# A change to a kernel

A Trainium2 kernel in raw Bass. Each change is traced through the code before it is run; then its result is given, and at the end why.

## The inputs

From the reference program:

~~~python
kernel_name = 'mk_gnn_resnorm_d4_gnn_r8_45e8c2'
~~~

The reference program's inputs, by name, type and shape:

~~~text
x: float32 [6250, 128]
src: int32 [206250]
dst: int32 [206250]
edge_type_8: int32 [206250]
edge_weight1: float32 [206250, 1]
node_vec1: float32 [6250, 1]
L0_gnn_W1: float32 [128, 128]
L0_gnn_b1: float32 [128]
L0_gnn_W2: float32 [128, 128]
L0_gnn_b2: float32 [128]
L0_gnn_eps: float32 [1]
L0_gnn_gamma: float32 [128]
L0_gnn_beta: float32 [128]
L1_gnn_bn0_gamma: float32 [128]
L1_gnn_bn0_beta: float32 [128]
L1_gnn_W1: float32 [128, 128]
L1_gnn_b1: float32 [128]
L1_gnn_bn1_gamma: float32 [128]
L1_gnn_bn1_beta: float32 [128]
L1_gnn_W2: float32 [128, 128]
L1_gnn_b2: float32 [128]
L1_gnn_bn2_gamma: float32 [128]
L1_gnn_bn2_beta: float32 [128]
L2_gnn_W1: float32 [8, 128, 128]
L2_gnn_root1: float32 [128, 128]
L2_gnn_b1: float32 [128]
L2_gnn_W2: float32 [8, 128, 128]
L2_gnn_root2: float32 [128, 128]
L2_gnn_b2: float32 [128]
L2_gnn_W3: float32 [8, 128, 128]
L2_gnn_root3: float32 [128, 128]
L2_gnn_b3: float32 [128]
L2_gnn_res_w: float32 [128, 128]
L2_gnn_res_b: float32 [128]
L3_gnn_W_lin: float32 [128, 128]
L3_gnn_a: float32 [256]
L3_gnn_gamma: float32 [128]
L3_gnn_beta: float32 [128]
~~~

## The kernel

This version passes the check below. Parts that the changes do not touch are left out, as marked.

~~~python
import concourse.bass as bass
from concourse import mybir
from contextlib import ExitStack
F32 = mybir.dt.float32
I32 = mybir.dt.int32
U32 = mybir.dt.uint32
ALU = mybir.AluOpType
ACT = mybir.ActivationFunctionType
AX = mybir.AxisListType
P = 128
N, E, D, REL = 6250, 206250, 128, 8
TILES = -(-N // P)
NPAD = TILES * P
LAST = N - (TILES - 1) * P
UNROLL = 16
HALF = UNROLL // 2
COLS = -(-E // (P * UNROLL)) * UNROLL
LASTCOLS = E - (P - 1) * COLS
CHUNKS = -(-(E // P + TILES) // UNROLL) * UNROLL
TURNS = CHUNKS // UNROLL
WIDE = CHUNKS * 4
ACCW = NPAD + P
PER = CHUNKS // P
PSLOTS = 2
ROW = D + 2
# ... lines 26 to 31 stand in the diff
class Stage(ExitStack):
    number = 0
    def __init__(self, nc):
        super().__init__()
        self.nc, self.own = nc, []
        Stage.number += 1
    def sem(self, name):
        self.own.append(self.nc.alloc_semaphore(f"{name}_{Stage.number}"))
        return self.own[-1]
    def sems(self, *names):
        return [self.sem(name) for name in names]
    def __exit__(self, *failure):
        super().__exit__(*failure)
        if self.own:
            self.nc.clear_and_free_semaphores(self.own)
            self.nc.all_engine_barrier()
class Memory:
    def __init__(self, nc, cs):
# ... lines 50 to 56 stand in the diff
        self.tile_of = sb("tile_of", [1, CHUNKS], I32)
        self.iota = sb("iota", [P, P])
        self.part = sb("part", [P, 1])
# ... lines 60 to 67 stand in the diff
        self.eps = self.small[:, 511:512]
        self.rows = sb("rows", [P, UNROLL, ROW])
        self.hot = sb("hot", [P, UNROLL, P])
        self.idx = sb("idx", [P, UNROLL], I32)
        self.recs = sb("recs", [P, UNROLL, 4])
        self.psum = [cs.enter_context(nc.psum_tensor(f"ps{i}", [P, 512], F32)) for i in range(8)]
        self.gathered = [cs.enter_context(nc.semaphore(f"gathered{u}")) for u in range(UNROLL)]
        self.gathered_to = 0
        self.written = [cs.enter_context(nc.semaphore(f"written{h}")) for h in range(2)]
        self.records = nc.dram_tensor("records", [CHUNKS * P + COLS, 4], F32, kind="Internal").ap()
        self.map = nc.dram_tensor("map", [CHUNKS], I32, kind="Internal").ap()
        self.edge_row = sb("edge_row", [P, CHUNKS], I32)
        self.edge_norm = sb("edge_norm", [P, CHUNKS])
        self.turned = sb("turned", [P, 2, P])
        self.kind = sb("kind", [P, PSLOTS, REL])
        self.count = sb("count", [P, (TILES + 1) * REL])
        self.dinv = sb("dinv", [P, TILES + 1])
        self.weights = sb("weights", [P, REL * D])
# ... lines 86 to 92 stand in the diff
        made = cs.sem("made")
        block = cs.enter_context(nc.Block())
        @block.gpsimd
        def _(pool):
            pool.iota(m.iota[:, :], [[1, P]], base=0, channel_multiplier=0, allow_small_or_imprecise_dtypes=True)
            pool.iota(m.part[:, :], [[0, 1]], base=0, channel_multiplier=1, allow_small_or_imprecise_dtypes=True)
            pool.memset(m.eps, LN_EPS)
            pool.memset(m.mean[:, :], 1.0 / D)
            pool.memset(m.ones[:, :], 1.0).then_inc(made, 1)
            pool.wait_ge(made, 1)
            pool.affine_select(out=m.ident[:, :], in_=m.ones[:, :], compare_op=ALU.is_equal, fill=0.0,
                               base=0, pattern=[[-1, P]], channel_multiplier=1)
            pool.affine_select(out=m.before[:, :], in_=m.ones[:, :], compare_op=ALU.is_gt, fill=0.0,
                               base=0, pattern=[[1, P]], channel_multiplier=-1)
def load_edges(nc, m, src, dst, etype, weight):
    raw = [m.big[0][:, k * COLS:(k + 1) * COLS] for k in range(4)]
    src_i, dst_i, type_i = (r.bitcast(I32) for r in raw[:3])
    rec = m.big[1][:, 0:4 * COLS].rearrange("p (c f) -> p c f", f=4)
    bin_f = m.big[2][:, 0:COLS]
    bin_i = m.big[3][:, 0:COLS].bitcast(I32)
    place_i = m.big[3][:, COLS:2 * COLS].bitcast(I32)
    with Stage(nc) as cs:
        blank, loaded, split, built, stored = cs.sems("blank", "loaded", "split", "built", "stored")
        block = cs.enter_context(nc.Block())
        @block.sync
        def _(sp):
            sp.wait_ge(blank, 4)
            for t, f in ((dst_i, dst), (src_i, src), (type_i, etype), (raw[3], weight)):
                for a, b in ((0, 112), (112, P - 1)):
                    sp.dma_start(t[a:b, :], f[a * COLS:b * COLS].rearrange("(p c) -> p c", c=COLS)).then_inc(loaded, 16)
                sp.dma_start(t[P - 1:P, 0:LASTCOLS],
                             f[(P - 1) * COLS:E].rearrange("(p c) -> p c", p=1)).then_inc(loaded, 16)
            sp.wait_ge(built, 2)
            sp.dma_start(m.records[0:CHUNKS * P, :].rearrange("(p c) f -> p (c f)", p=P), m.big[4][:, :]).then_inc(stored, 16)
            sp.wait_ge(stored, 16)
        @block.gpsimd
        def _(pool):
            empty = m.big[4][:, :].rearrange("p (c f) -> p c f", f=4)
            pool.memset(empty[:, :, :], 0.0).then_inc(built, 1)
            pool.wait_ge(built, 1)
            pool.memset(empty[:, :, 1], -1.0).then_inc(built, 1)
        @block.vector
        def _(dve):
# ... lines 136 to 138 left out
            dve.memset(raw[3][:, LASTCOLS:COLS], 0.0).then_inc(blank, 1)
            dve.wait_ge(loaded, 16 * 12)
# ... lines 141 to 148 left out
def sort_edges(nc, m):
# ... lines 150 to 153 left out
    slot = m.big[3][:, 0:COLS]
# ... lines 155 to 159 left out
    rec = m.big[1][:, 0:4 * COLS].rearrange("p (c f) -> p c f", f=4)
    total = m.small[:, 0:TILES]
    first = m.small[:, 64:64 + TILES]
# ... lines 163 to 171 left out
    with Stage(nc) as cs:
        made, counted, summed, step, mapped, map_out, map_in = cs.sems("made", "counted", "summed", "step", "mapped", "map_out", "map_in")
        block = cs.enter_context(nc.Block())
        @block.gpsimd
        def _(pool):
            pool.iota(bin_no, [[1, TILES]], base=0, channel_multiplier=0, allow_small_or_imprecise_dtypes=True).then_inc(made, 1)
            pool.iota(chunk_no, [[1, PER]], base=0, channel_multiplier=PER, allow_small_or_imprecise_dtypes=True).then_inc(made, 1)
            pool.iota(behind, [[1, COLS]], base=CHUNKS * P, channel_multiplier=0, allow_small_or_imprecise_dtypes=True).then_inc(made, 1)
            pool.memset(one, 1.0).then_inc(made, 1)
        @block.tensor
        def _(pe):
            pe.wait_ge(counted, TILES)
            pe.matmul(before_ps, m.before[:, :], total, start=True, stop=True).then_inc(summed, 1)
            pe.matmul(total_ps, m.ones[:, :], total, start=True, stop=True).then_inc(summed, 1)
        @block.vector
        def _(dve):
            steps = [0]
# ... lines 189 to 233 left out
        def _(sp):
            sp.wait_ge(mapped, 1)
            sp.dma_start(m.map.rearrange("(p c) -> p c", p=P), map_i).then_inc(map_out, 16)
            sp.wait_ge(map_out, 16)
            sp.dma_start(m.tile_of[0:1, :], m.map.rearrange("(p c) -> p c", p=1)).then_inc(map_in, 16)
            sp.wait_ge(map_in, 16)
    with Stage(nc) as cs:
        staged, begun = cs.sems("staged", "begun")
        written = m.written
        block = cs.enter_context(nc.Block())
        @block.scalar
        def _(act):
            def stage(i, h):
                act.copy(m.idx[:, h * HALF:(h + 1) * HALF], row_i[:, bass.ds(i * UNROLL + h * HALF, HALF)]).then_inc(staged, 1)
                act.copy(m.recs[:, h * HALF:(h + 1) * HALF, :], rec[:, bass.ds(i * UNROLL + h * HALF, HALF), :]).then_inc(staged, 1)
            stage(0, 0)
            stage(0, 1)
            with act.Fori(1, COLS // UNROLL) as i:
                for h in range(2):
                    act.wait_ge(written[h], 16 * HALF * i)
                    stage(i, h)
            for h in range(2):
                act.wait_ge(written[h], 16 * HALF * (COLS // UNROLL))
        @block.gpsimd
        def _(pool):
            with pool.Fori(0, COLS // UNROLL) as i:
                for h in range(2):
                    pool.wait_ge(staged, 4 * i + 2 * h + 2)
                    pool.sem_inc(begun, 1)
                    for u in range(h * HALF, (h + 1) * HALF):
                        pool.indirect_dma_start(m.records, bass.IndirectOffsetOnAxis(ap=m.idx[:, u:u + 1].bitcast(U32), axis=0),
                                                m.recs[:, u, :], None).then_inc(written[h], 16)
    with Stage(nc) as cs:
        back = cs.sem("back")
        block = cs.enter_context(nc.Block())
        rec = m.big[0][:, :].rearrange("p (c f) -> p c f", f=4)
        @block.sync
        def _(sp):
            sp.dma_start(m.big[0][:, :], m.records[0:CHUNKS * P, :].rearrange("(p c) f -> p (c f)", p=P)).then_inc(back, 16)
# ... lines 273 to 279 stand in the diff
            act.wait_ge(back, 16)
            act.copy(m.edge_type[:, :], rec[:, :, 2])
            act.copy(m.edge_w[:, :], rec[:, :, 3])
    with Stage(nc) as cs:
        done = cs.sem("done")
        block = cs.enter_context(nc.Block())
# ... lines 286 to 292 stand in the diff
            dve.tensor_copy(m.edge_row[:, :], row_f)
def gather_sum(nc, m, table, rows_of, acc, weight=None, scale_rows=None, count=False, norm=False):
    with Stage(nc) as cs:
        staged, begun, ready, product, added = cs.sems("staged", "begun", "ready", "product", "added")
        scaled, counted, typed, turned, copied, looked, found, mine = cs.sems("scaled", "counted", "typed", "turned", "copied", "looked", "found", "mine")
        gathered, before = m.gathered, m.gathered_to
        m.gathered_to += 16 * TURNS
        block = cs.enter_context(nc.Block())
        side = m.psum[4:4 + PSLOTS]
        turn_ps = m.psum[6:8]
        @block.scalar
        def _(act):
            with act.Fori(0, TURNS) as i:
                for u in range(UNROLL):
                    if u % HALF == 0:
                        act.wait_ge(product, i * UNROLL + u + HALF)
                        act.copy(m.idx[:, u:u + HALF], rows_of[:, bass.ds(i * UNROLL + u, HALF)]).then_inc(staged, 1)
                    if scale_rows is not None:
                        act.wait_ge(gathered[u], before + 16 * (i + 1))
                        act.activation(m.rows[:, u, 0:D], m.rows[:, u, 0:D], ACT.Copy,
                                       scale=scale_rows[:, bass.ds(i * UNROLL + u, 1)]).then_inc(scaled, 1)
                    if norm:
                        act.wait_ge(turned, i * UNROLL + u + 1)
                        act.wait_ge(looked, i * UNROLL + u + 1)
                        act.copy(m.turned[:, u % 2, :], turn_ps[u % 2][:, 0:P]).then_inc(copied, 1)
        @block.gpsimd
        def _(pool):
            with pool.Fori(0, TURNS) as i:
                for h in range(2):
                    pool.wait_ge(staged, 2 * i + h + 1)
                    pool.sem_inc(begun, 1)
                    for u in range(h * HALF, (h + 1) * HALF):
                        pool.indirect_dma_start(m.rows[:, u, 0:D], None, table,
                                                bass.IndirectOffsetOnAxis(ap=m.idx[:, u:u + 1].bitcast(U32), axis=0),
                                                ).then_inc(gathered[u], 16)
        @block.tensor
        def _(pe):
            pe.sem_inc(product, UNROLL)
            pe.sem_inc(added, PSLOTS)
            pe.sem_inc(counted, PSLOTS)
            pe.sem_inc(looked, 2)
            pe.sem_inc(found, PSLOTS)
            pe.sem_inc(copied, 2)
            with pe.Fori(0, TURNS) as i:
                if norm:
                    _, tiles = nc.values_load_multi_w_load_instructions(
                        m.tile_of[0:1, bass.ds(i * UNROLL, UNROLL)], engines=[pe.engine], min_val=0, max_val=TILES,
                        skip_runtime_bounds_check_because="a chunk's tile counts bins, of which there are TILES")
                def look_up(u):
                    pe.wait_ge(copied, 2 + i * UNROLL + u + 1)
                    pe.wait_ge(found, i * UNROLL + u + 1)
# ... lines 344 to 365 left out
        def _(dve):
            with dve.Fori(0, TURNS) as i:
                _, tiles = nc.values_load_multi_w_load_instructions(
                    m.tile_of[0:1, bass.ds(i * UNROLL, UNROLL)], engines=[dve.engine], min_val=0, max_val=TILES,
                    skip_runtime_bounds_check_because="a chunk's tile counts bins, of which there are TILES")
                def add(u):
# ... lines 372 to 376 left out
                    if count:
                        dve.wait_ge(mine, i * UNROLL + u + 1)
                        dve.wait_ge(counted, PSLOTS + i * UNROLL + u)
                        at = m.count[:, bass.ds(tiles[u] * REL, REL)]
# ... lines 381 to 383 left out
                    at = acc[:, bass.ds(tiles[u] * P, P)]
# ... lines 385 to 403 left out
def linear(nc, m, w, x, out, func=ACT.Identity, bias=0.0, times=None):
    with Stage(nc) as cs:
        product, taken = cs.sems("product", "taken")
        block = cs.enter_context(nc.Block())
        @block.tensor
        def _(pe):
            pe.sem_inc(taken, 2)
            with pe.Fori(0, BLKS // 2) as j:
                for k in range(2):
                    pe.wait_ge(taken, 2 * j + k + 1)
                    pe.matmul(m.psum[k][:, 0:BLK], w, x[:, bass.ds((2 * j + k) * BLK, BLK)],
                              start=True, stop=True).then_inc(product, 1)
        @block.scalar
        def _(act):
            with act.Fori(0, BLKS // 2) as j:
                for k in range(2):
                    act.wait_ge(product, 2 * j + k + 1)
                    act.activation(out[:, bass.ds((2 * j + k) * BLK, BLK)], m.psum[k][:, 0:BLK], func,
                                   bias=bias).then_inc(taken, 1)
        if times is not None:
            @block.vector
            def _(dve):
                with dve.Fori(0, BLKS // 2) as j:
                    for k in range(2):
                        dve.wait_ge(taken, 2 * j + k + 3)
                        at = out[:, bass.ds((2 * j + k) * BLK, BLK)]
                        dve.tensor_tensor(at, at, times[:, bass.ds((2 * j + k) * BLK, BLK)], ALU.mult)
SETS = 4
def write_table(nc, m, x, width, stage, store, scale=None):
    step = min(width, 512)
    banks = width // step
    with Stage(nc) as cs:
        held, product, taken = cs.sems("held", "product", "taken")
        stored = [cs.sem(f"stored{k}") for k in range(SETS)]
        block = cs.enter_context(nc.Block())
        turns = TILES // SETS
        assert turns * SETS + 1 == TILES
        @block.vector
        def _(dve):
            def tile(j, k):
                dve.wait_ge(product, (j * SETS + k + 1) * banks)
                dve.tensor_copy(m.hot[:, k, :], x[:, bass.ds((j * SETS + k) * P, P)]).then_inc(held, 1)
            dve.sem_inc(product, SETS * banks)
            with dve.Fori(0, turns) as j:
                for k in range(SETS):
                    tile(j, k)
            tile(turns, 0)
# ... lines 451 to 490 left out
def batch_norm(nc, m, x, out, gamma, beta, func=ACT.Identity):
# ... lines 492 to 495 left out
    mv, std, rstd, scale, shift = (m.bnc[:, 6 * parts + o:6 * parts + o + n] for o, n in ((0, 2), (2, 1), (3, 1), (4, 1), (5, 1)))
    with Stage(nc) as cs:
        step, rooted, ready = cs.sems("step", "rooted", "ready")
        block = cs.enter_context(nc.Block())
# ... lines 500 to 514 left out
        def _(act):
            act.wait_ge(step, parts + 1)
            act.activation(std, mv[:, 1:2], ACT.Sqrt, bias=m.eps).then_inc(rooted, 1)
            act.wait_ge(ready, 1)
            act.activation(out[:, 0:NPAD], x[:, 0:NPAD], func, bias=shift, scale=scale)
def combine(nc, m, parts):
    with Stage(nc) as cs:
        step = cs.sem("step")
        block = cs.enter_context(nc.Block())
        @block.vector
        def _(dve):
            for n, (out, in0, scalar, in1, op0, op1) in enumerate(parts):
                if n:
                    dve.wait_ge(step, n)
                dve.scalar_tensor_tensor(out, in0, scalar, in1, op0, op1).then_inc(step, 1)
def layer_norm(nc, m, x, out, tmp):
    with Stage(nc) as cs:
        mean, centred, squared, var, rooted, inverse, done = cs.sems("mean", "centred", "squared", "var", "rooted", "inverse", "done")
        block = cs.enter_context(nc.Block())
        sq = [tmp[:, k * BLK:(k + 1) * BLK] for k in range(2)]
        std = [tmp[:, (2 + k) * BLK:(3 + k) * BLK] for k in range(2)]
        at = lambda a, j, k: a[:, bass.ds((2 * j + k) * BLK, BLK)]
# ... lines 537 to 571 left out
def turn_tiles(nc, m, source, target):
    with Stage(nc) as cs:
        held, turned, taken = cs.sems("held", "turned", "taken")
        block = cs.enter_context(nc.Block())
# ... lines 576 to 578 left out
        def _(dve):
            dve.sem_inc(turned, group)
            with dve.Fori(0, group) as j:
                for k in range(group):
                    dve.wait_ge(turned, j * group + k + 1)
                    dve.tensor_copy(m.hot[:, k, :], source[:, bass.ds((j * group + k) * P, P)]).then_inc(held, 1)
        @block.tensor
        def _(pe):
            pe.sem_inc(taken, group)
            with pe.Fori(0, group) as j:
                for k in range(group):
                    pe.wait_ge(held, j * group + k + 1)
                    pe.wait_ge(taken, j * group + k + 1)
                    pe.transpose(m.psum[k][:, 0:P], m.hot[:, k, :], m.ident[:, :]).then_inc(turned, 1)
        @block.scalar
        def _(act):
            with act.Fori(0, group) as j:
                for k in range(group):
                    act.wait_ge(turned, group + j * group + k + 1)
                    act.copy(target[:, bass.ds((j * group + k) * P, P)], m.psum[k][:, 0:P]).then_inc(taken, 1)
def load_vectors(nc, m, a):
    with Stage(nc) as cs:
        clear, loaded, done = cs.sems("clear", "loaded", "done")
        block = cs.enter_context(nc.Block())
# ... lines 603 to 606 left out
        def _(dve):
            dve.memset(x_rows[:, full, :], 0.0).then_inc(clear, 1)
            dve.wait_ge(loaded, 16 * (len(VECTORS) + 1))
            dve.tensor_scalar(m.one_eps, m.one_eps, 1.0, None, ALU.add)
        @block.sync
        def _(sp):
            with nc.allow_non_contiguous_dma("a word to a partition"):
                for n, name in enumerate(VECTORS):
                    sp.dma_start(m.par[:, n:n + 1], a[name].rearrange("(p o) -> p o", o=1)).then_inc(loaded, 16)
                sp.dma_start(m.one_eps, a["L0_gnn_eps"].rearrange("(p o) -> p o", o=1).to_broadcast([P, 1])).then_inc(loaded, 16)
            sp.dma_start(x_rows[:, 0:full, :], a["x"][0:full * P, :].rearrange("(t p) d -> p t d", p=P)).then_inc(done, 16)
            sp.wait_ge(clear, 1)
            sp.dma_start(x_rows[0:LAST, full, :], a["x"][full * P:N, :]).then_inc(done, 16)
            sp.wait_ge(done, 32)
def load(nc, m, pairs, zero=()):
    with Stage(nc) as cs:
        loaded = cs.sem("loaded")
        block = cs.enter_context(nc.Block())
        @block.sync
        def _(sp):
            for out, in_ in pairs:
                sp.dma_start(out, in_).then_inc(loaded, 16)
            if pairs:
                sp.wait_ge(loaded, 16 * len(pairs))
        if zero:
            @block.vector
            def _(dve):
                for z in zero:
                    dve.memset(z, 0.0)
def degrees(nc, m, wide):
    with Stage(nc) as cs:
        step, rooted, spread, product, taken = cs.sems("step", "rooted", "spread", "product", "taken")
        block = cs.enter_context(nc.Block())
# ... lines 640 to 658 left out
        def _(act):
            act.wait_ge(step, 1)
            act.activation(m.dinv[:, :], m.dinv[:, :], ACT.Sqrt, bias=1.0).then_inc(rooted, 1)
            with act.Fori(0, group) as j:
                for k in range(group):
                    act.wait_ge(product, group + j * group + k + 1)
                    act.copy(wide[:, bass.ds((j * group + k) * P, P)], m.psum[k][:, 0:P]).then_inc(taken, 1)
        @block.tensor
        def _(pe):
            pe.sem_inc(taken, group)
            with pe.Fori(0, group) as j:
                for k in range(group):
                    pe.wait_ge(spread, j * group + k + 1)
                    pe.wait_ge(taken, j * group + k + 1)
                    pe.matmul(m.psum[k][:, 0:P], m.ones[:, :], m.hot[:, k, :], start=True, stop=True).then_inc(product, 1)
def attention_table(nc, m, x, stage, target_score):
    turns = TILES // SETS
    a_source, a_target = m.weights[:, 2 * D:3 * D], m.weights[:, 3 * D:4 * D]
    with Stage(nc) as cs:
        held, product, taken, scored = cs.sems("held", "product", "taken", "scored")
        stored = [cs.sem(f"stored{k}") for k in range(SETS)]
        block = cs.enter_context(nc.Block())
        @block.vector
        def _(dve):
            def hold(j, k):
                dve.wait_ge(product, j * SETS + k + 1)
                dve.tensor_copy(m.hot[:, k, :], x[:, bass.ds((j * SETS + k) * P, P)]).then_inc(held, 1)
            def score(j, k):
                dve.wait_ge(taken, SETS + j * SETS + k + 1)
                dve.scalar_tensor_tensor(m.hot[:, SETS + k, :], stage(k)[:, 0:D], 1.0, a_source, ALU.mult, ALU.mult,
                                         accum_out=stage(k)[:, D:D + 1]).then_inc(scored, 1)
                dve.scalar_tensor_tensor(m.hot[:, 2 * SETS + k, :], stage(k)[:, 0:D], 1.0, a_target, ALU.mult, ALU.mult,
                                         accum_out=target_score[:, bass.ds(j * SETS + k, 1)]).then_inc(scored, 1)
            dve.sem_inc(product, SETS)
            with dve.Fori(0, turns) as j:
# ... lines 694 to 697 left out
                dve.wait_ge(scored, 2 * SETS * (j + 1))
# ... lines 699 to 701 left out
        def _(pe):
            def tile(j, k):
                pe.wait_ge(held, j * SETS + k + 1)
                pe.wait_ge(taken, j * SETS + k + 1)
                pe.matmul(m.psum[k][:, 0:D], m.hot[:, k, :], m.weights[:, D:2 * D], start=True, stop=True).then_inc(product, 1)
            pe.sem_inc(taken, SETS)
# ... lines 708 to 711 left out
        @block.scalar
        def _(act):
            def tile(j, k):
                act.wait_ge(product, SETS + j * SETS + k + 1)
                act.copy(stage(k)[:, 0:D], m.psum[k][:, 0:D]).then_inc(taken, 1)
            for k in range(SETS):
                tile(0, k)
            with act.Fori(1, turns) as j:
                for k in range(SETS):
                    act.wait_ge(stored[k], 16 * j)
                    tile(j, k)
            act.wait_ge(stored[0], 16 * turns)
            tile(turns, 0)
        @block.sync
        def _(sp):
            def tile(j, k):
                sp.wait_ge(scored, 2 * (j * SETS + k + 1))
                sp.dma_start(m.att_table[bass.ds((j * SETS + k) * P, P), :], stage(k)).then_inc(stored[k], 16)
            with sp.Fori(0, turns) as j:
                for k in range(SETS):
                    tile(j, k)
            tile(turns, 0)
# ... lines 734 to 916 stand in the diff
        @block.tensor
        def _(pe):
            pe.transpose(m.psum[0][:, 0:D], W[:, 0:D], m.ident[:, :]).then_inc(turned, 1)
        @block.scalar
        def _(act):
            act.wait_ge(turned, 1)
# ... lines 923 to 943 stand in the diff
    shape = [P, TILES, D]
    view = lambda b: b.rearrange("p (t d) -> p t d", d=D)
    sums = acc[:, 0:TILES * ROW].rearrange("p (t r) -> p t r", r=ROW)
    x, y, tmp = view(x), view(y), view(tmp)
    z, mean, var = (m.small[:, 128 + 64 * n:128 + 64 * n + TILES] for n in range(3))
    gamma, beta = m.weights[:, 4 * D:5 * D], m.weights[:, 5 * D:6 * D]
    per_node = lambda v: v.unsqueeze(2).to_broadcast(shape)
    per_feature = lambda v: v.unsqueeze(1).to_broadcast(shape)
    with Stage(nc) as cs:
        step, asked, rooted, stored = cs.sems("step", "asked", "rooted", "stored")
        block = cs.enter_context(nc.Block())
        @block.vector
        def _(dve):
            steps = [0]
            def then(ins):
                steps[0] += 1
                ins.then_inc(step, 1)
                dve.wait_ge(step, steps[0])
            def norm(turn):
                then(dve.tensor_reduce(mean, y, AX.X, ALU.add))
                then(dve.tensor_scalar(mean, mean, 1.0 / D, None, ALU.mult))
                then(dve.tensor_tensor(y, y, per_node(mean), ALU.subtract))
                then(dve.tensor_tensor(tmp, y, y, ALU.mult))
                then(dve.tensor_reduce(var, tmp, AX.X, ALU.add))
                dve.tensor_scalar(var, var, 1.0 / D, None, ALU.mult).then_inc(asked, 1)
                dve.wait_ge(rooted, turn)
# ... lines 970 to 980 left out
            dve.tensor_tensor(y, y, per_node(var), ALU.mult).then_inc(asked, 1)
        @block.scalar
        def _(act):
            for turn in (1, 2):
                act.wait_ge(asked, turn)
                act.activation(var, var, ACT.Sqrt, bias=m.eps).then_inc(rooted, 1)
        @block.sync
        def _(sp):
            full = TILES - 1
            sp.wait_ge(asked, 3)
            sp.dma_start(out[0:full * P, :].rearrange("(t p) d -> p t d", p=P), y[:, 0:full, :]).then_inc(stored, 16)
            sp.dma_start(out[full * P:N, :], y[0:LAST, full, :]).then_inc(stored, 16)
            sp.wait_ge(stored, 32)
# ... lines 994 to 996 left out
def build(nc, a, out):
    with ExitStack() as cs:
        m = Memory(nc, cs)
        vec = {name: m.par[:, n:n + 1] for n, name in enumerate(VECTORS)}
        B = [b[:, 0:NPAD] for b in m.big]
# ... lines 1002 to 1008 left out
        load(nc, m, [(W[:, 0:D], a["L0_gnn_W1"]), (W[:, D:2 * D], a["L0_gnn_W2"]),
                     (B[4][:, 0:N], a["node_vec1"].rearrange("n o -> o n").to_broadcast([P, N]))],
             zero=[acc_whole, m.count[:, :], B[4][:, N:NPAD]])
# ... lines 1012 to 1052 left out
        block = cs.enter_context(nc.Block())
        @block.scalar
        def _(act):
            act.activation(out, x, ACT.Relu, bias=bias)
# ... lines 1057 to 1071 left out
~~~

## The check

Each version is built for the chip and then run in the instruction-level simulator with its race detector on. The run must end, and the outputs must be finite and agree with the reference within bounds. A version can fail by a data race, a semaphore race, a deadlock, NaN or inf, wrong values, a read of memory that it has not written, or a refusal by the build. The simulator fills memory that was never written with NaN and refuses most reads of bytes that still belong to an earlier tile. The race detector takes semaphore waits and drains, with what follows from them, as order. Queue order serves between TensorE's matmuls and transposes, except in the row-tile case below; on another engine it does not order a compute instruction's write after an earlier compute instruction's read, whatever the distance. It also counts as data races, when nothing orders them, two engines on one PSUM bank and 32-partition quadrant, reads included; two matmuls from different row tiles of one tiling mode into one bank and quadrant; and two Pool instructions in which different Q7 cores both read or both write the same 16 partitions, the cores being counted from each operand's start partition. A wait on an engine's compute instruction covers its earlier compute instructions. Most reads of SBUF or PSUM bytes last written under another tensor's name are refused, padding included.

## Change 1, to the kernel above

~~~diff
--- before.py
+++ after.py
@@ -26,6 +26,7 @@
 LN_EPS = 1e-5
 LEAK = 0.2
 LOW = -3.0e38
+FLOOR = -1.0e30
 BLK = 448
 BLKS = NPAD // BLK
 assert BLKS * BLK == NPAD and BLKS % 2 == 0
@@ -50,7 +51,7 @@
         def sb(name, shape, dt=F32):
             return cs.enter_context(nc.sbuf_tensor(name, shape, dt))
         self.big = [sb(f"big{i}", [P, WIDE]) for i in range(5)]
-        self.edge_src = sb("edge_src", [P, CHUNKS], I32)
+        self.edge_src = sb("edge_src", [P, CHUNKS + HALF], I32)
         self.edge_dst = sb("edge_dst", [P, CHUNKS])
         self.edge_type = sb("edge_type", [P, CHUNKS])
         self.edge_w = sb("edge_w", [P, CHUNKS])
@@ -60,8 +61,7 @@
         self.ident = sb("ident", [P, P])
         self.before = sb("before", [P, P])
         self.ones = sb("ones", [P, P])
-        self.shifted = sb("shifted", [P, 2, P])
-        self.seen = sb("seen", [P, HALF, 2])
+        self.target_score = sb("target_score", [P, TILES + 1])[:, :]
         self.mean = sb("mean", [P, P])
         self.small = sb("small", [P, 512])
         self.one_eps = self.small[:, 510:511]
@@ -86,7 +86,6 @@
         self.par = sb("par", [P, 24])
         self.bnc = sb("bnc", [P, 25 * 6 + 8])
         self.att_table = nc.dram_tensor("att_table", [NPAD, ROW], F32, kind="Internal").ap()
-        self.att_rows = nc.dram_tensor("att_rows", [2 * TURNS, P, HALF * ROW], F32, kind="Internal").ap()
         self.table = nc.dram_tensor("table", [REL * NPAD, D], F32, kind="Internal").ap()
 def make_constants(nc, m):
     with Stage(nc) as cs:
@@ -273,7 +272,8 @@
         @block.vector
         def _(dve):
             dve.wait_ge(back, 16)
-            dve.tensor_copy(m.edge_src[:, :], rec[:, :, 0].bitcast(I32))
+            dve.memset(m.edge_src[:, CHUNKS:], 0)
+            dve.tensor_copy(m.edge_src[:, 0:CHUNKS], rec[:, :, 0].bitcast(I32))
             dve.tensor_copy(m.edge_dst[:, :], rec[:, :, 1])
         @block.scalar
         def _(act):
@@ -286,7 +286,7 @@
         src_f, row_f = m.big[1][:, 0:CHUNKS], m.big[1][:, CHUNKS:2 * CHUNKS]
         @block.vector
         def _(dve):
-            dve.tensor_copy(src_f, m.edge_src[:, :]).then_inc(done, 1)
+            dve.tensor_copy(src_f, m.edge_src[:, 0:CHUNKS]).then_inc(done, 1)
             dve.wait_ge(done, 1)
             dve.scalar_tensor_tensor(row_f, m.edge_type[:, :], float(NPAD), src_f, ALU.mult, ALU.add).then_inc(done, 1)
             dve.wait_ge(done, 2)
@@ -734,183 +734,159 @@
             sp.wait_ge(stored[0], 16 * (turns + 1))
             for k in range(1, SETS):
                 sp.wait_ge(stored[k], 16 * turns)
-def gather_max(nc, m, top):
-    with Stage(nc) as cs:
-        staged, begun, ready, shifted, turned, found, top_of = cs.sems(
-            "staged", "begun", "ready", "shifted", "turned", "found", "top_of")
-        kept = [cs.sem(f"kept{h}") for h in range(2)]
+def wait(engine, sem, count):
+    if not isinstance(count, int) or count > 0:
+        engine.wait_ge(sem, count)
+def attend(nc, m, acc, neg_target, neg_max):
+    QUARTER = UNROLL // 4
+    with Stage(nc) as cs:
+        (staged, begun, marked, lifted, turned, summed, scored, lowest, new_max, grown, kept, powered, shrunk, back, weights,
+         product, added) = cs.sems("staged", "begun", "marked", "lifted", "turned", "summed", "scored", "lowest", "new_max", "grown",
+                                   "kept", "powered", "shrunk", "back", "weights", "product", "added")
         gathered, before = m.gathered, m.gathered_to
         m.gathered_to += 16 * TURNS
         block = cs.enter_context(nc.Block())
-        turn_ps = m.psum[0:2]
-        @block.scalar
-        def _(act):
-            def stage(i, h):
-                act.copy(m.idx[:, h * HALF:(h + 1) * HALF], m.edge_src[:, bass.ds(i * UNROLL + h * HALF, HALF)]).then_inc(staged, 1)
-            def shift(i, u):
-                act.wait_ge(ready, i * UNROLL + u + 1)
-                act.wait_ge(gathered[u], before + 16 * (i + 1))
-                act.wait_ge(turned, i * UNROLL + u + 1)
-                act.activation(m.shifted[:, u % 2, :], m.hot[:, u, :], ACT.Identity, bias=m.rows[:, u, D:D + 1]).then_inc(shifted, 1)
-            stage(0, 0)
-            stage(0, 1)
-            with act.Fori(0, TURNS - 1) as i:
-                for h in range(2):
-                    for u in range(h * HALF, (h + 1) * HALF):
-                        shift(i, u)
-                    act.wait_ge(kept[h], 16 * (i + 1))
-                    act.wait_ge(shifted, i * UNROLL + (h + 1) * HALF)
-                    stage(i + 1, h)
+        mark = m.hot[:, 0:2, :]
+        lift = m.hot[:, 2:4, :]
+        score = m.hot[:, 4:6, :]
+        power = m.hot[:, 6:8, :]
+        weight = m.hot[:, 8:10, :]
+        both = m.hot[:, 10:12, :]
+        turn_ps, back_ps, sums = m.psum[0:2], m.psum[2:4], m.psum[4:6]
+        low = m.small[:, 480:482]
+        neg = m.small[:, 482:484]
+        drop = m.small[:, 484:486]
+        factor = m.small[:, 486:490]
+        def tiles_of(engine, first, n):
+            _, tiles = nc.values_load_multi_w_load_instructions(
+                m.tile_of[0:1, bass.ds(first, n)], engines=[engine.engine], min_val=0, max_val=TILES,
+                skip_runtime_bounds_check_because="a chunk's tile counts bins, of which there are TILES")
+            return tiles
+        def turns(engine, lags, steps, needs_tiles):
+            deepest = max(lags)
+            tiles = tiles_of(engine, 0, UNROLL) if needs_tiles else None
             for u in range(UNROLL):
-                shift(TURNS - 1, u)
+                for lag in lags:
+                    if u >= lag:
+                        steps(0, u - lag, lag, tiles and tiles[u - lag])
+            with engine.Fori(1, TURNS) as i:
+                tiles = tiles_of(engine, i * UNROLL - deepest, UNROLL + deepest) if needs_tiles else None
+                for u in range(UNROLL):
+                    for lag in lags:
+                        steps(i, u - lag, lag, tiles and tiles[deepest + u - lag])
+            tiles = tiles_of(engine, TURNS * UNROLL - deepest, deepest) if needs_tiles and deepest else None
+            for u in range(deepest):
+                for lag in lags:
+                    if lag > u:
+                        steps(TURNS, u - lag, lag, tiles and tiles[deepest + u - lag])
         @block.gpsimd
         def _(pool):
             with pool.Fori(0, TURNS) as i:
-                for h in range(2):
-                    pool.wait_ge(staged, 2 * i + h + 1)
-                    pool.sem_inc(begun, 1)
-                    for u in range(h * HALF, (h + 1) * HALF):
-                        pool.indirect_dma_start(m.rows[:, u, :], None, m.att_table,
-                                                bass.IndirectOffsetOnAxis(ap=m.idx[:, u:u + 1].bitcast(U32), axis=0),
-                                                ).then_inc(gathered[u], 16)
-        @block.sync
-        def _(sp):
-            with sp.Fori(0, TURNS) as i:
-                for h in range(2):
-                    for u in range(h * HALF, (h + 1) * HALF):
-                        sp.wait_ge(gathered[u], before + 16 * (i + 1))
-                    sp.dma_start(m.att_rows[bass.ds(i * 2 + h, 1), :, :].rearrange("o p f -> (o p) f"),
-                                 m.rows[:, h * HALF:(h + 1) * HALF, :].rearrange("p u f -> p (u f)")).then_inc(kept[h], 16)
-            for h in range(2):
-                sp.wait_ge(kept[h], 16 * TURNS)
+                for u in range(UNROLL):
+                    if u % QUARTER == 0:
+                        pool.wait_ge(staged, 4 * i + u // QUARTER + 1)
+                        pool.sem_inc(begun, 1)
+                    pool.indirect_dma_start(m.rows[:, u, :], None, m.att_table,
+                                            bass.IndirectOffsetOnAxis(ap=m.idx[:, u:u + 1].bitcast(U32), axis=0),
+                                            ).then_inc(gathered[u], 16)
+        @block.scalar
+        def _(act):
+            def stage(turn, q):
+                at = bass.ds(turn * UNROLL + q * QUARTER, QUARTER)
+                act.copy(m.idx[:, q * QUARTER:(q + 1) * QUARTER], m.edge_src[:, at]).then_inc(staged, 1)
+            def steps(i, u, lag, tile):
+                c = i * UNROLL + u
+                if lag == 1:
+                    act.wait_ge(turned, c + 1)
+                    wait(act, scored, c - 1)
+                    act.activation(both[:, u % 2, :], turn_ps[u % 2][:, 0:P], ACT.Identity,
+                                   bias=m.target_score[:, bass.ds(tile, 1)]).then_inc(summed, 1)
+                elif lag == 3:
+                    act.wait_ge(back, c + 1)
+                    wait(act, product, c - 1)
+                    act.copy(weight[:, u % 2, :], back_ps[u % 2][:, 0:P]).then_inc(weights, 1)
+                elif lag == 0:
+                    slot = u % UNROLL
+                    act.wait_ge(marked, c + 1)
+                    act.wait_ge(gathered[slot], before + 16 * (i + 1))
+                    wait(act, turned, c - 1)
+                    act.activation(lift[:, u % 2, :], mark[:, u % 2, :], ACT.Identity,
+                                   bias=m.rows[:, slot, D:D + 1]).then_inc(lifted, 1)
+                    if u % QUARTER == 0:
+                        q = (u // QUARTER + 2) % 4
+                        if q < 2:
+                            ahead = i + 1
+                        else:
+                            ahead = i
+                        if not isinstance(ahead, int) or ahead > 0:
+                            act.wait_ge(product, (ahead - 1) * UNROLL + (q + 1) * QUARTER)
+                            stage(ahead, q)
+                else:
+                    act.wait_ge(kept, c + 1)
+                    wait(act, back, c - 1)
+                    act.activation(power[:, u % 2, :], score[:, u % 2, :], ACT.Exp, bias=neg[:, u % 2:u % 2 + 1]).then_inc(powered, 1)
+                    wait(act, added, c - 3)
+                    act.activation(factor[:, u % 4:u % 4 + 1], drop[:, u % 2:u % 2 + 1], ACT.Exp).then_inc(shrunk, 1)
+            for q in range(4):
+                stage(0, q)
+            turns(act, (1, 0, 3, 2), steps, True)
         @block.tensor
         def _(pe):
-            pe.sem_inc(turned, 2)
-            pe.sem_inc(found, 2)
-            with pe.Fori(0, TURNS) as i:
-                for u in range(UNROLL):
-                    pe.wait_ge(shifted, i * UNROLL + u + 1)
-                    pe.wait_ge(found, i * UNROLL + u + 1)
-                    pe.transpose(turn_ps[u % 2][:, 0:P], m.shifted[:, u % 2, :], m.ident[:, :]).then_inc(turned, 1)
-        @block.vector
-        def _(dve):
-            dve.sem_inc(top_of, 1)
-            with dve.Fori(0, TURNS) as i:
-                _, tiles = nc.values_load_multi_w_load_instructions(
-                    m.tile_of[0:1, bass.ds(i * UNROLL, UNROLL)], engines=[dve.engine], min_val=0, max_val=TILES,
-                    skip_runtime_bounds_check_because="a chunk's tile counts bins, of which there are TILES")
-                def reduce(u):
-                    dve.wait_ge(turned, 2 + i * UNROLL + u + 1)
-                    dve.tensor_reduce(m.seen[:, u % HALF, 0:1], turn_ps[u % 2][:, 0:P], AX.X, ALU.max).then_inc(found, 1)
-                    dve.wait_ge(found, 2 + i * UNROLL + u + 1)
-                    dve.wait_ge(top_of, i * UNROLL + u + 1)
-                    at = top[:, bass.ds(tiles[u], 1)]
-                    dve.tensor_tensor(at, at, m.seen[:, u % HALF, 0:1], ALU.max).then_inc(top_of, 1)
-                for u in range(UNROLL):
-                    dve.tensor_scalar(m.hot[:, u, :], m.iota[:, :], m.edge_dst[:, bass.ds(i * UNROLL + u, 1)], LOW,
-                                      ALU.not_equal, ALU.mult).then_inc(ready, 1)
-                    if u >= 2:
-                        reduce(u - 2)
-                reduce(UNROLL - 2)
-                reduce(UNROLL - 1)
-def attend(nc, m, acc):
-    with Stage(nc) as cs:
-        ready, turned, copied, looked, seen, raw, powered, weighted, product, added, step = cs.sems(
-            "ready", "turned", "copied", "looked", "seen", "raw", "powered", "weighted", "product", "added", "step")
-        loaded = [cs.sem(f"loaded{h}") for h in range(2)]
-        block = cs.enter_context(nc.Block())
-        turn_ps, side, sums = m.psum[0:2], m.psum[2:4], m.psum[4:6]
-        power = m.small[:, 480:480 + UNROLL]
-        leaky = m.small[:, 496:496 + HALF]
-        def tiles_of(engine, i):
-            _, tiles = nc.values_load_multi_w_load_instructions(
-                m.tile_of[0:1, bass.ds(i * UNROLL, UNROLL)], engines=[engine.engine], min_val=0, max_val=TILES,
-                skip_runtime_bounds_check_because="a chunk's tile counts bins, of which there are TILES")
-            return tiles
-        @block.sync
-        def _(sp):
-            with sp.Fori(0, TURNS) as i:
-                for h in range(2):
-                    sp.wait_ge(product, i * UNROLL + (h + 1) * HALF)
-                    sp.dma_start(m.rows[:, h * HALF:(h + 1) * HALF, :].rearrange("p u f -> p (u f)"),
-                                 m.att_rows[bass.ds(i * 2 + h, 1), :, :].rearrange("o p f -> (o p) f")).then_inc(loaded[h], 16)
-        @block.tensor
-        def _(pe):
-            pe.sem_inc(product, UNROLL)
-            pe.sem_inc(added, 2)
-            pe.sem_inc(copied, 2)
-            pe.sem_inc(seen, 2)
-            pe.sem_inc(looked, 2)
-            with pe.Fori(0, TURNS) as i:
-                tiles = tiles_of(pe, i)
-                for h in range(2):
-                    for u in range(h * HALF, (h + 1) * HALF):
-                        c = i * UNROLL + u
-                        pe.wait_ge(ready, c + 1)
-                        pe.wait_ge(copied, c + 1)
-                        pe.transpose(turn_ps[u % 2][:, 0:P], m.hot[:, u, :], m.ident[:, :]).then_inc(turned, 1)
-                        pe.wait_ge(copied, c + 3)
-                        pe.wait_ge(seen, c + 1)
-                        pe.matmul(side[u % 2][:, 0:2], m.turned[:, u % 2, :], m.count[:, bass.ds(tiles[u] * REL, 2)],
-                                  start=True, stop=True).then_inc(looked, 1)
-                    for u in range(h * HALF, (h + 1) * HALF):
-                        c = i * UNROLL + u
-                        pe.wait_ge(weighted, c + 1)
-                        pe.wait_ge(added, c + 1)
-                        pe.matmul(sums[u % 2][:, 0:ROW], m.hot[:, u, :], m.rows[:, u, :], start=True, stop=True).then_inc(product, 1)
-        @block.scalar
-        def _(act):
-            with act.Fori(0, TURNS) as i:
-                for h in range(2):
-                    for u in range(h * HALF, (h + 1) * HALF):
-                        c = i * UNROLL + u
-                        act.wait_ge(turned, c + 1)
-                        act.wait_ge(looked, c + 1)
-                        act.copy(m.turned[:, u % 2, :], turn_ps[u % 2][:, 0:P]).then_inc(copied, 1)
-                    act.wait_ge(raw, 2 * i + h + 1)
-                    act.activation(power[:, h * HALF:(h + 1) * HALF], leaky, ACT.Exp).then_inc(powered, 1)
-        @block.vector
-        def _(dve):
-            with dve.Fori(0, TURNS) as i:
-                tiles = tiles_of(dve, i)
-                for h in range(2):
-                    for u in range(h * HALF, (h + 1) * HALF):
-                        c = i * UNROLL + u
-                        dve.wait_ge(product, c + 1)
-                        dve.tensor_scalar(m.hot[:, u, :], m.iota[:, :], m.edge_dst[:, bass.ds(c, 1)], None,
-                                          ALU.is_equal).then_inc(ready, 1)
-                        if u % HALF:
-                            dve.wait_ge(looked, 2 + c)
-                            dve.tensor_copy(m.seen[:, u % HALF - 1, :], side[(u - 1) % 2][:, 0:2]).then_inc(seen, 1)
-                    last = i * UNROLL + (h + 1) * HALF
-                    dve.wait_ge(looked, 2 + last)
-                    dve.tensor_copy(m.seen[:, HALF - 1, :], side[1][:, 0:2]).then_inc(seen, 1)
-                    dve.wait_ge(seen, 2 + last)
-                    dve.wait_ge(loaded[h], 16 * (i + 1))
-                    n = 2 * (2 * i + h)
-                    score = m.rows[:, h * HALF:(h + 1) * HALF, D]
-                    dve.tensor_tensor(leaky, score, m.seen[:, :, 1], ALU.add).then_inc(step, 1)
-                    dve.wait_ge(step, n + 1)
-                    dve.scalar_tensor_tensor(leaky, leaky, LEAK, leaky, ALU.mult, ALU.max).then_inc(step, 1)
-                    dve.wait_ge(step, n + 2)
-                    dve.tensor_tensor(leaky, leaky, m.seen[:, :, 0], ALU.subtract).then_inc(raw, 1)
-                    dve.wait_ge(powered, 2 * i + h + 1)
-                    for u in range(h * HALF, (h + 1) * HALF):
-                        dve.tensor_scalar(m.hot[:, u, :], m.hot[:, u, :], power[:, u:u + 1], None, ALU.mult).then_inc(weighted, 1)
-                    for u in range(h * HALF, (h + 1) * HALF):
-                        c = i * UNROLL + u
-                        dve.wait_ge(product, UNROLL + c + 1)
-                        dve.wait_ge(added, 2 + c)
-                        at = acc[:, bass.ds(tiles[u] * ROW, ROW)]
-                        dve.tensor_tensor(at, at, sums[u % 2][:, 0:ROW], ALU.add).then_inc(added, 1)
+            def steps(i, u, lag, tile):
+                c = i * UNROLL + u
+                if lag == 0:
+                    pe.wait_ge(lifted, c + 1)
+                    wait(pe, summed, c - 1)
+                    pe.transpose(turn_ps[u % 2][:, 0:P], lift[:, u % 2, :], m.ident[:, :]).then_inc(turned, 1)
+                elif lag == 2:
+                    pe.wait_ge(powered, c + 1)
+                    wait(pe, weights, c - 1)
+                    pe.transpose(back_ps[u % 2][:, 0:P], power[:, u % 2, :], m.ident[:, :]).then_inc(back, 1)
+                else:
+                    pe.wait_ge(weights, c + 1)
+                    wait(pe, added, c - 1)
+                    pe.matmul(sums[u % 2][:, 0:ROW], weight[:, u % 2, :], m.rows[:, u % UNROLL, :],
+                              start=True, stop=True).then_inc(product, 1)
+            turns(pe, (0, 2, 3), steps, False)
+        @block.vector
+        def _(dve):
+            def steps(i, u, lag, tile):
+                c = i * UNROLL + u
+                if lag == 0:
+                    wait(dve, lifted, c - 1)
+                    dve.tensor_scalar(mark[:, u % 2, :], m.iota[:, :], m.edge_dst[:, bass.ds(c, 1)], LOW,
+                                      ALU.not_equal, ALU.mult).then_inc(marked, 1)
+                elif lag == 4:
+                    dve.wait_ge(product, c + 1)
+                    dve.wait_ge(shrunk, c + 1)
+                    wait(dve, added, c)
+                    at = acc[:, bass.ds(tile * ROW, ROW)]
+                    dve.scalar_tensor_tensor(at, at, factor[:, u % 4:u % 4 + 1], sums[u % 2][:, 0:ROW],
+                                             ALU.mult, ALU.add).then_inc(added, 1)
+                else:
+                    at = neg_max[:, bass.ds(tile, 1)]
+                    dve.wait_ge(summed, c + 1)
+                    wait(dve, powered, c - 1)
+                    dve.scalar_tensor_tensor(score[:, u % 2, :], both[:, u % 2, :], LEAK, both[:, u % 2, :],
+                                             ALU.mult, ALU.max).then_inc(scored, 1)
+                    dve.wait_ge(scored, c + 1)
+                    dve.tensor_reduce(low[:, u % 2:u % 2 + 1], score[:, u % 2, :], AX.X, ALU.max, negate=True).then_inc(lowest, 1)
+                    wait(dve, shrunk, c - 1)
+                    wait(dve, kept, c)
+                    dve.wait_ge(lowest, c + 1)
+                    dve.tensor_tensor(neg[:, u % 2:u % 2 + 1], low[:, u % 2:u % 2 + 1], at, ALU.min).then_inc(new_max, 1)
+                    dve.wait_ge(new_max, c + 1)
+                    dve.tensor_tensor(drop[:, u % 2:u % 2 + 1], neg[:, u % 2:u % 2 + 1], at, ALU.subtract).then_inc(grown, 1)
+                    dve.tensor_copy(at, neg[:, u % 2:u % 2 + 1]).then_inc(kept, 1)
+            turns(dve, (0, 4, 1), steps, True)
 def attention(nc, m, a, out):
     B = [b[:, 0:NPAD] for b in m.big]
     W = m.weights
     spread = lambda f, n: f.rearrange("(o d) -> o d", o=1).to_broadcast([P, n])
-    target_score, top = m.small[:, 0:TILES + 1], m.small[:, 64:64 + TILES + 1]
+    target_score, neg_max = m.target_score, m.small[:, 64:64 + TILES + 1]
     load(nc, m, [(W[:, 0:D], a["L3_gnn_W_lin"]), (W[:, 2 * D:4 * D], spread(a["L3_gnn_a"], 2 * D)),
                  (W[:, 4 * D:5 * D], spread(a["L3_gnn_gamma"], D)), (W[:, 5 * D:6 * D], spread(a["L3_gnn_beta"], D))],
-         zero=[m.big[1][:, 0:(TILES + 1) * ROW], m.count[:, :], target_score])
+         zero=[m.big[1][:, 0:(TILES + 1) * ROW], target_score])
     with Stage(nc) as cs:
         turned = cs.sem("turned")
         block = cs.enter_context(nc.Block())
@@ -923,21 +899,10 @@
             act.copy(W[:, D:2 * D], m.psum[0][:, 0:D])
         @block.vector
         def _(dve):
-            dve.memset(top, LOW)
+            dve.memset(neg_max, -FLOOR)
             dve.memset(m.rows[:, 0:SETS, D + 1:D + 2], 1.0)
     attention_table(nc, m, B[0], lambda k: m.rows[:, k, :], target_score)
-    gather_max(nc, m, top)
-    with Stage(nc) as cs:
-        step = cs.sem("step")
-        block = cs.enter_context(nc.Block())
-        pair = m.count[:, :].rearrange("p (t r) -> p t r", r=REL)
-        @block.vector
-        def _(dve):
-            dve.tensor_copy(pair[:, :, 1], target_score)
-            dve.tensor_tensor(top, top, target_score, ALU.add).then_inc(step, 1)
-            dve.wait_ge(step, 1)
-            dve.scalar_tensor_tensor(pair[:, :, 0], top, LEAK, top, ALU.mult, ALU.max)
-    attend(nc, m, m.big[1])
+    attend(nc, m, m.big[1], target_score, neg_max)
     turn_tiles(nc, m, B[0], B[3])
     finish(nc, m, m.big[1], B[3], B[2], B[4], out)
 def finish(nc, m, acc, x, y, tmp, out):
~~~

### Trace

1. Hunks in order. (a) Adds `FLOOR = -1e30`. (b) `edge_src` widens to `CHUNKS + HALF` columns. (c) `shifted` and `seen` go; `target_score` becomes its own tensor `[P, 50]`. (d) `att_rows` goes. (e) A memset of the `edge_src` tail is added and the copy narrows to `0:CHUNKS`. (f) The read of `edge_src` narrows. (g) `gather_max` and `attend` merge into one lagged pipeline over `hot` slots 0 to 11, PSUM banks 0 to 5, `small[:, 480:490]` and 17 semaphores. (h) `neg_max` takes `small[:, 64:114]`; `m.count` is no longer zeroed. (i) `neg_max` starts at +1e30; the combining stage goes.

2. Constants. TILES = 49. E // P = 1611, and 1611 + 49 = 1660, so CHUNKS = 1664 and TURNS = 104. SBUF grows by 32 + 200 bytes a partition and loses over 1 KiB. No printed line still reads `m.seen`, `m.shifted` or `m.count` in the attention path.

3. Staging. Turn 0 stages q = 0..3, so `staged` = 4. In `steps` at i = 0, u = 0 and 4 give q = 2 and 3 with `ahead` = 0, skipped. At u = 8, q = 0 and `ahead` = 1. Later turns stage (i,2), (i,3), (i+1,0), (i+1,1), so `stage(t, q)` is increment 4t + q + 1, which matches the Pool wait `4 * i + u // QUARTER + 1`. The furthest read is `stage(104, 1)`: columns 1668 to 1671 of 1672, written by the memset in hunk (e). In bounds and written.

4. Reuse of `idx` and `rows`. `stage(ahead, q)` waits on `product >= (ahead - 1) * 16 + (q + 1) * 4`. Those matmuls read the rows of the earlier turn and follow, through `lifted`, the `gathered` waits, so the earlier gathers have finished with `idx`. Can the wait be met? At i = 0, u = 8 it needs `product >= 4`. The matmul of chunk 3 needs `weights >= 4`, which ACT issued at step 6. It is met. At i = 50, u = 0, q = 2 it needs 796, chunk 795, copied at step 798 of ACT. Also met.

5. Cycles. At step s ACT runs both(s-1), lift(s), weight(s-3), power(s-2). PE runs T1(s), T2(s-2), M(s-3). DVE runs mark(s), add(s-4), score(s-1). both(s-1) needs T1(s-1), which needs lift(s-1) of the step before. M(s-3) needs `added >= s-4`, the add of chunk s-5 from DVE step s-1. add(s-4) needs M(s-4) from PE step s-1 and `shrunk` from ACT step s-2. power(s-2) needs `kept` from DVE step s-1 and `added >= s-5`. Every wait points to an earlier step or an earlier place in the same step, and the epilogue of `turns` issues chunks up to 1663 for every lag. No deadlock shows.

6. PSUM banks. `turn_ps`: PE writes after `summed >= c - 1`, ACT reads after `turned >= c + 1`. `back_ps`: written after `weights >= c - 1`, read after `back >= c + 1`. `sums`: written after `added >= c - 1`, read after `product >= c + 1`; 130 columns fit a bank. Each bank has one reader engine and alternates under semaphores.

7. SBUF double buffers. `mark` waits on `lifted >= c - 1`, `lift` on `turned >= c - 1`, `both` on `scored >= c - 1`, `score` on `powered >= c - 1`, `power` on `back >= c - 1`, `weight` on `product >= c - 1`. `factor` has four slots and waits on `added >= c - 3`, the add of chunk c-4. `low`, `neg` and `drop` of chunk c-2 are covered by `powered >= c - 1`, which follows `kept >= c - 1`, and `drop` also by `shrunk >= c - 1`. ACT reads `drop` after `kept >= c + 1`, a later DVE instruction than the `drop` write, which covers it. `acc` waits on `added >= c`. These all close.

8. The running maximum. The last lines of the lag-1 branch on DVE are:
`dve.wait_ge(new_max, c + 1)`
`dve.tensor_tensor(drop[...], neg[...], at, ALU.subtract).then_inc(grown, 1)`
`dve.tensor_copy(at, neg[...]).then_inc(kept, 1)`
The subtract reads `at`, the column `neg_max[:, tile]`. The next instruction writes the same column. What orders the write after that read? The wait on `new_max` covers the `min` instruction, which is earlier than the subtract. `grown` is incremented, and no line on any engine waits on it. No wait or drain stands between the two instructions. The Trainium skill, in "VectorE: DVE Perf Modes", states that a Vector instruction that is not held can start before earlier ones finish; both operands here start in quadrant 0. The check does not take queue order on DVE as ordering a write after an earlier read. The pair is unordered on chunk 0, at DVE step u = 1 of turn 0, on every schedule.

9. Does a NaN come earlier? `mark` holds 0 or -3e38; `lift` and `both` add small scores and stay finite. The leaky step gives max(-6e37, -3e38) = -6e37 for masked entries. `low` is at most 6e37, and `neg` = min(low, 1e30). For a node with no edge in the chunk, `neg` = 1e30, `drop` = 0, factor 1, and exp(-6e37 + 1e30) = 0. For a first edge `drop` is about -1e30, factor 0 on a zeroed `acc`. All finite. Rows column D + 1 is set to 1.0 before `attention_table` stores the rows.

10. Build. New operands: a bias at a register offset, `m.target_score[:, bass.ds(tile, 1)]`, of the same form as `scale=scale_rows[:, bass.ds(...)]`; one PSUM input on the accumulate; `negate=True` on `tensor_reduce`. ACT loads 19 tile values in the loop and DVE 20, against 16 before; the Trainium skill does not say how many registers are free. `wait` skips counts of 0 or below, and loop counts begin at c = 12. Nothing printed shows a refusal.

11. Weighing. The write-after-read on `neg_max` in step 8 is certain and arises in the first chunk. A register shortage at build would come earlier but is only possible. Deadlock, bounds and NaN closed. The forecast is a data race between the subtract and the copy into `at`.

Verdict before the run: it fails with a data race (chance of passing: 5 in 100).

### Result

The version failed with a data race.

~~~text
RaceCondition: Single-core race (core 0)
WRITE(small) without proper synchronization with prior op READ(small) which is DVE instruction #26050, but this WRITE is only synchronized with DVE instructions through #26049.
Prior Instruction I-10815 : DVE TensorTensor wait:S[new_max_63]>=1 out=[dt.float32@small_set+484:[[512, 128], [1, 1]]] in=[dt.float32@small_set+482:[[512, 128], [1, 1]], dt.float32@small_set:R[DVE_tmp_10812][[512, 128], [1, 1]]] op=AluOpType.subtract  update:S[grown_63]++1
Current Instruction I-10816 : DVE TensorCopy out=[dt.float32@small_set:R[DVE_tmp_10812][[512, 128], [1, 1]]] in=[dt.float32@small_set+482:[[512, 128], [1, 1]]]  update:S[kept_63]++1
~~~

## Trying a fix

Step 8 found this fault: I-10815 is the subtract reading `at`, I-10816 the `tensor_copy` into it, both on `small`. The copy is ordered only through DVE #26049, not #26050. `grown_63` already marks the subtract's completion, so a repair can wait on it before the copy.

~~~diff
--- before.py
+++ after.py
@@ -878,4 +878,5 @@
                     dve.wait_ge(new_max, c + 1)
                     dve.tensor_tensor(drop[:, u % 2:u % 2 + 1], neg[:, u % 2:u % 2 + 1], at, ALU.subtract).then_inc(grown, 1)
+                    dve.wait_ge(grown, c + 1)
                     dve.tensor_copy(at, neg[:, u % 2:u % 2 + 1]).then_inc(kept, 1)
             turns(dve, (0, 4, 1), steps, True)
~~~

The subtract of chunk c is the only increment of `grown` for that chunk, so `c + 1` covers its read before `at` is overwritten. It depends on no other engine after issue, so no cycle is added. `kept` then also follows the `drop` write. The other slot waits recount as closed. The run stopped at the first chunk, so the risk left is a later fault in the loop, or values from `Exp` at about -6e37. Chance of passing: 87 in 100.

The patched version passed the check.

The run confirms the missing order on `neg_max` and shows no second fault behind it, though the patched version was not run on a chip. The patch cures the fault: the copy now waits for the completion of the subtract of the same chunk. It keeps every part of the change. `grown`, incremented but unused before, now has its waiter.

## Why change 1 failed

The deciding rule comes from the check: outside TensorE, queue order does not order a compute instruction's write after an earlier compute instruction's read. Before the change `gather_max` updated each column of `top` with a single in-place `tensor_tensor`, and the waits on `top_of` ordered one update after another, so no separate instruction overwrote a value still being read.

The Trainium skill, in "VectorE: DVE Perf Modes", says that an unheld Vector instruction may start before earlier ones finish. The stale data that it reports from measurement is for a read after a write, and the run here is of the simulator, so harm from this pair on a chip is not shown.

The trace in hindsight. The forecast was right, and step 8 decided it: it names the pair, the unused `grown` and chunk 0.

Step 9 is false in "For a node with no edge in the chunk, `neg` = 1e30": `neg` is then the stored value of `at`, which is 1e30 only before the node's first edge; `drop` is still 0. For the same reason its "`neg` = min(low, 1e30)" holds only until then: the code takes the minimum of `low` and `at`. Step 10 is false for ACT in "against 16 before": ACT loaded no tile values in the removed code; 16 holds for DVE.

Step 10 accepted the register-offset bias by likeness to passing code and left the register count open. The version built and ran, which settles both for the build. The patched version passes, so steps 3 to 7 missed no fault that the check sees.

To carry over. Check each instruction that overwrites a value against the earlier ones that read the old value, and on any engine but TensorE against those on the same engine too. Where both are compute instructions, a semaphore wait on the reader or on a later compute instruction of its engine, a drain, or an order that follows from these must stand between them. A semaphore that is incremented and never waited on marks a place to look.
